# A change to a kernel

A Trainium2 kernel in raw Bass for eight cores. Each change is traced through the code before it is run; then its result is given, and at the end why.

## The inputs

From the reference program:

~~~python
kernel_name = 'mk_flamingo_gated_d4_seqx_r8_6dfb48'
~~~

The reference program's inputs, by name, type and shape, before any split over the cores:

~~~text
x: float32 [4, 512, 128]
ctx_1024: float32 [4, 77, 128]
mask_Bx1xSxS2_if1: int32 [4, 1, 512, 77]
mask_BxS2_bk0: bool [4, 77]
g_xattn: float32 [4]
g_ffn: float32 [4]
L0_xattn_qkv_w: float32 [384, 128]
L0_xattn_qkv_b: float32 [384]
L0_xattn_sa_out_w: float32 [128, 128]
L0_xattn_sa_out_b: float32 [128]
L0_xattn_in_proj_w: float32 [384, 128]
L0_xattn_in_proj_b: float32 [384]
L0_xattn_mha_out_w: float32 [128, 128]
L0_xattn_mha_out_b: float32 [128]
L0_xattn_lin1_w: float32 [512, 128]
L0_xattn_lin1_b: float32 [512]
L0_xattn_lin2_w: float32 [128, 512]
L0_xattn_lin2_b: float32 [128]
L0_xattn_ln1_g: float32 [128]
L0_xattn_ln1_b: float32 [128]
L0_xattn_ln2_g: float32 [128]
L0_xattn_ln2_b: float32 [128]
L0_xattn_ln3_g: float32 [128]
L0_xattn_ln3_b: float32 [128]
L0_ffn_gate_w: float32 [16, 128]
L0_ffn_gate_b: float32 [16]
L0_ffn_We1: float32 [16, 128, 64]
L0_ffn_be1: float32 [16, 64]
L0_ffn_We2: float32 [16, 64, 128]
L0_ffn_be2: float32 [16, 128]
L0_ffn_We3: float32 [16, 128, 64]
L0_ffn_be3: float32 [16, 64]
L0_ffn_ws1: float32 [128, 128]
L0_ffn_bs1: float32 [128]
L0_ffn_ws2: float32 [128, 128]
L0_ffn_bs2: float32 [128]
L0_ffn_ws3: float32 [128, 128]
L0_ffn_bs3: float32 [128]
L1_xattn_Wv: float32 [8, 8]
L1_xattn_Wk: float32 [8, 8]
L1_xattn_Wq: float32 [8, 8]
L1_xattn_Wo: float32 [128, 128]
L1_xattn_bo: float32 [128]
L1_ffn_gate_w: float32 [8, 128]
L1_ffn_gate_b: float32 [8]
L1_ffn_W1: float32 [8, 128, 512]
L1_ffn_b1: float32 [8, 512]
L1_ffn_W2: float32 [8, 512, 128]
L1_ffn_b2: float32 [8, 128]
L2_xattn_ln_x_w: float32 [128]
L2_xattn_ln_x_b: float32 [128]
L2_xattn_ln_l_w: float32 [128]
L2_xattn_ln_l_b: float32 [128]
L2_xattn_Wq: float32 [128, 512]
L2_xattn_Wkv: float32 [128, 1024]
L2_xattn_q_scale: float32 [64]
L2_xattn_k_scale: float32 [64]
L2_xattn_Wo: float32 [512, 128]
L2_xattn_ln_o_w: float32 [128]
L2_xattn_ln_o_b: float32 [128]
L2_ffn_gate_w: float32 [8, 128]
L2_ffn_expert_bias: float32 [8]
L2_ffn_w1: float32 [8, 128, 352]
L2_ffn_w2: float32 [8, 352, 128]
L2_ffn_w3: float32 [8, 128, 352]
L3_xattn_Wq1: float32 [128, 128]
L3_xattn_Wk1: float32 [128, 128]
L3_xattn_Wv1: float32 [128, 128]
L3_xattn_Wq2: float32 [128, 128]
L3_xattn_Wk2: float32 [128, 128]
L3_xattn_Wv2: float32 [128, 128]
L3_xattn_fc1_w: float32 [128, 128]
L3_xattn_fc1_b: float32 [128]
L3_xattn_fc2_w: float32 [128, 128]
L3_xattn_fc2_b: float32 [128]
L3_xattn_ln1_g: float32 [128]
L3_xattn_ln1_b: float32 [128]
L3_xattn_ln2_g: float32 [128]
L3_xattn_ln2_b: float32 [128]
L3_xattn_ln3_g: float32 [128]
L3_xattn_ln3_b: float32 [128]
L3_ffn_W_fc: float32 [512, 128]
L3_ffn_b_fc: float32 [512]
L3_ffn_A_fc: float32 [16, 128]
L3_ffn_B_fc: float32 [512, 16]
L3_ffn_W_proj: float32 [128, 512]
L3_ffn_b_proj: float32 [128]
L3_ffn_A_proj: float32 [16, 512]
L3_ffn_B_proj: float32 [128, 16]
~~~

## The kernel

This version passes the check below. Parts that the changes do not touch are left out, as marked.

~~~python
from contextlib import ExitStack
import concourse.bass as bass
from concourse import mybir
F32 = mybir.dt.float32
I32 = mybir.dt.int32
U8 = mybir.dt.uint8
U16 = mybir.dt.uint16
BF16 = mybir.dt.bfloat16
ALU = mybir.AluOpType
ACT = mybir.ActivationFunctionType
AX = mybir.AxisListType
P = 128
B, T, S2 = 4, 512, 77
NT = T // P
HALF = T // 2
CORES = 8
J = 2
OWN, OTHER = 0, 1
# ... lines 19 to 39 left out
PAIR_NORMS = ["l0_in", "l0_1", "l0_2", "l0_3", "l0_moe", "l1_in", "l1_moe"]
OWN_NORMS = ["l2_lat", "l2_out", "l2_moe", "l3_in", "l3_1"]
HALF_NORMS = ["l3_2", "l3_3", "l3_ffn"]
def starts(widths):
    out, at = {}, 0
# ... lines 45 to 49 left out
class Order:
    def __init__(self, *pair, own=()):
        self.pair, self.own = list(pair), list(own)
    def __call__(self, name, j=J - 1):
        if name in self.pair:
            return self.pair.index(name) * J + j + 1
        return len(self.pair) * J + self.own.index(name) + 1
# ... lines 57 to 59 left out
    def tag(self, ins):
        ins.then_inc(self.s, 1)
        self.n += 1
# ... lines 63 to 65 left out
    def link(self, ins):
        self.tag(ins)
        self.settle()
def flamingo_kernel(nc, x, ctx_t, ctx_k, attn_mask, key_mask, earlier, half, gates, blocks, cols, rows, consts, picks, own_values,
                    gate16, be2, l1_gate, l2_gate, We1, We2, We3, W1, W2, w1, w2, w3, A_fc, B_fc, A_proj, B_proj, out):
    with ExitStack() as ctx:
# ... lines 72 to 80 left out
        psum = ctx.enter_context(nc.psum_tensor("psum", [P, 8, 512], F32))
        def bank(j, k):
            return psum[:, 4 * j + k, :]
# ... lines 84 to 87 left out
        picks_sb = sb("picks_sb", [P, P + 8 + 8 * P], U16)
# ... lines 89 to 103 left out
        own_values_sb = sb("own_values_sb", [P, 2, 5 * P], U16)
# ... lines 105 to 108 left out
        def blk(name):
            return blocks_sb[:, BLOCKS.index(name), :]
        def col(name):
            i = COLS.index(name)
            return cols_sb[:, i:i + 1]
# ... lines 114 to 124 left out
        FA = [sb(f"FA{j}", [P, T]) for j in range(J)]
        FB = [sb(f"FB{j}", [P, T]) for j in range(J)]
        FC = [sb(f"FC{j}", [P, T]) for j in range(J)]
# ... lines 128 to 136 left out
        def take(n, rows_=P):
            a = arena[0:rows_, used[0]:used[0] + n]
            used[0] += n
            assert used[0] <= 15104, used[0]
            return a
# ... lines 142 to 149 left out
        loaded_l0 = sem("loaded_l0")
# ... lines 151 to 159 left out
        ROUNDS = [(0, 1), (B - 1, B - 2)]
# ... lines 161 to 164 left out
        def setup_pe(pe):
# ... lines 166 to 168 left out
            nc.tensor.matmul(psum[:, 1, 0:P], blk("l1_k"), blk("l1_q"), start=True, stop=True).then_inc(fold_prod, 1)
# ... lines 170 to 175 left out
        def setup_dve(dve):
            dve.wait_ge(loaded, 16 * len(FIRST_LOADS))
            nc.vector.tensor_tensor(qk_scale[:, :], col("l2_qs"), col("l2_ks"), ALU.mult).then_inc(setup_most, 1)
# ... lines 179 to 181 left out
            nc.vector.tensor_copy(blk("l1_q"), psum[:, 1, 0:P]).then_inc(folded, 1)
# ... lines 183 to 185 left out
            nc.vector.tensor_tensor(gated_bias[:, 1:2], col("l1_bo"), tg_sb[:, 1:2], ALU.mult).then_inc(folded, 1)
# ... lines 187 to 195 left out
        def stages_of(r):
            LAST = r == len(ROUNDS) - 1
            def rsem(name):
                return sem(f"{name}_{r}")
            norm_in = rsem("norm_in")
            norm_var = rsem("norm_var")
            norm_rstd = rsem("norm_rstd")
            norm_xn = rsem("norm_xn")
            norm_out = rsem("norm_out")
            norm_T = rsem("norm_T")
# ... lines 206 to 246 left out
            def dve_norm_stats(dve, ch, name, j):
                n = norm_tiles(name)
                dve.wait_ge(norm_in, norm(name, j))
                for t in range(n):
                    ch.tag(nc.vector.bn_stats(stats[j][:, t, :], norm_bank(name, j, 3)[:, t * P:(t + 1) * P]))
                ch.settle()
                for t in range(n):
                    ch.tag(nc.vector.bn_aggr(mv[j][:, t, :], stats[j][:, t, :]))
                ch.settle()
                if name == "l2_lat":
                    ins = nc.vector.tensor_scalar(var[j][:, 0:n], mv[j][:, 0:n, 1], 1.0 + EPS, EPS * EPS,
                                                  ALU.mult, ALU.add)
                else:
                    ins = nc.vector.tensor_scalar(var[j][:, 0:n], mv[j][:, 0:n, 1], EPS, None, ALU.add)
                ins.then_inc(norm_var, 1)
            def dve_norm_scale(dve, name, j):
                dve.wait_ge(norm_rstd, norm(name, j))
                for t in range(norm_tiles(name)):
                    nc.vector.tensor_scalar(XN[j][:, t, :], norm_bank(name, j, 3)[:, t * P:(t + 1) * P],
                                            mv[j][:, t, 0:1], rstd[j][:, t:t + 1],
                                            ALU.subtract, ALU.mult).then_inc(norm_xn, 1)
# ... lines 268 to 272 left out
            def pool_norm(pool, name, lanes=None):
                n = norm_tiles(name)
                for j in lanes or lanes_of(name):
                    pool.wait_ge(norm_var, norm(name, j))
                    nc.gpsimd.tensor_tensor(rstd[j][:, 0:n], var[j][:, 0:n], minus_half[:, 0:n], ALU.pow)\
                        .then_inc(norm_rstd, 1)
            def act_norm(act, name, buf, g=None, b=None, lanes=None):
                for j in lanes or lanes_of(name):
                    act.wait_ge(norm_out, norm(name, j))
                    dst = buf[j][:, :] if name in PAIR_NORMS else buf[OWN][:, tokens(j)]
                    src = norm_bank(name, j, 2)
                    if g is None:
                        ins = nc.scalar.activation(dst, src, ACT.Identity)
                    else:
                        ins = nc.scalar.activation(dst, src, ACT.Identity, bias=col(b), scale=col(g))
                    ins.then_inc(norm_T, 1)
            def first_max(ch, src, oh, mx, first, n, t):
                wide = [P, t, n]
                ch.link(nc.vector.tensor_reduce(mx, src, AX.X, ALU.max))
                ch.link(nc.vector.tensor_tensor(oh, src, mx.unsqueeze(2).to_broadcast(wide), ALU.is_equal))
                ch.link(nc.vector.tensor_tensor(oh, oh, first.unsqueeze(1).to_broadcast(wide), ALU.mult))
                ch.link(nc.vector.tensor_reduce(mx, oh, AX.X, ALU.max))
                ch.link(nc.vector.tensor_tensor(oh, oh, mx.unsqueeze(2).to_broadcast(wide), ALU.is_equal))
# ... lines 296 to 303 stand in the diff
            ctx_flat_made = rsem("ctx_flat_made")
            att_padded = rsem("att_padded")
            HU = 8
            FLAT = HU * S2
            CHUNKS = -(-FLAT // P)
            GROUP = 32
            UNITS_OF = {"l0": 2, "l1": 4}
            HEAD_DIM = {"l0": 16, "l1": 8}
            att_units = {"l0": [(j, t, 0) for j in range(J) for t in range(NT)],
                         "l1": [(j, 2 * tp + s, h) for j in range(J) for tp in range(NT // 2) for h in range(2)
                                for s in range(2)]}
# ... lines 315 to 326 stand in the diff
            k_heads = [take(2 * HU * S2) for _ in range(J)]
            ctx_flat = [take(CHUNKS * P) for _ in range(J)]
            v_flat = [take(CHUNKS * P).rearrange("p (c f) -> p c f", f=P) for _ in range(J)]
            mask_in = [FC[j][:, 0:NT * S2].bitcast(I32) for j in range(J)]
            blocked = [sb(f"blocked{j}", [P, NT * S2], BF16)[:, :] for j in range(J)]
            def flat_values(j):
                return psum[:, 4 * j:4 * j + 2, :].rearrange("p b n -> p (b n)")[:, 4 * P - P:4 * P + 4 * P]
            def pe_keys_values(j, keys, values):
                nc.tensor.matmul(bank(j, 0)[:, 0:S2], keys, ctxT[j][:, :], start=True, stop=True)
                for c in range(CHUNKS):
                    last = nc.tensor.matmul(flat_values(j)[:, c * P:(c + 1) * P], ctx_flat[j][:, c * P:(c + 1) * P],
                                            values, start=True, stop=True)
                return last
            def dve_own_values(j, layer):
                own = own_values_sb[:, ("l0", "l1").index(layer), :].bitcast(BF16)
                return nc.vector.tensor_tensor(v_flat[j].rearrange("p c f -> p (c f)"), flat_values(j), own, ALU.mult)
            def group_parts(layer, group):
# ... lines 344 to 351 stand in the diff
                return psum[:, 4:6, :].rearrange("p b n -> p (b n)")[:, 0:CHUNKS * P]
            def by_head(w):
# ... lines 354 to 379 stand in the diff
                        last = nc.tensor.transpose(turned_chunks()[:, c * P:(c + 1) * P],
                                                   weights[u % RING][:, c * P:(c + 1) * P], ident)
                    last.then_inc(att_turned, 1)
                def outputs_of(b):
                    j, t, _ = units[ub * b]
                    pe.wait_ge(att_moved, base + ub * (b + 1))
                    parts_of = [group_parts(layer, g) for g in range(P // GROUP)]
                    for i in range(max(len(chunks) for _, chunks in parts_of)):
                        for g, (half, chunks) in enumerate(parts_of):
                            if i < len(chunks):
                                rows_ = slice(g * GROUP, (g + 1) * GROUP)
                                w = weights_t[(b * ub // 2 + half) % 4]
                                last = nc.tensor.matmul(psum[rows_, 6 + j, t * P:(t + 2) * P],
                                                        v_flat[j][:, chunks[i], rows_], w[:, chunks[i], :],
# ... lines 394 to 416 stand in the diff
                if second_norm:
                    second_norm()
                for n in range(1, RING - 1):
                    exps(n)
                for n in range(len(units)):
                    u, g, s = base + n, n // 2, n % 2
                    if n + RING - 1 < len(units):
                        exps(n + RING - 1)
                    act.wait_ge(att_turned, u + 1)
                    if g >= 4:
                        act.wait_ge(att_pv, base + 2 * (g - 4) + 2)
                    nc.scalar.activation(weights_t[g % 4][:, :, s * P:(s + 1) * P],
                                         turned_chunks().rearrange("p (c q) -> p c q", q=P), ACT.Copy).then_inc(att_moved, 1)
                    if n in meanwhile:
# ... lines 431 to 482 stand in the diff
                for j in range(J):
                    pe_norm_in(pe, "l0_in", j, XT[j][:, :], 0 if r == 0 else None)
                if r == 0:
                    setup_pe(pe)
                    pe_keep_warm(bank(1, 2), 4)
                    setup_spread_pe(pe)
                    pe.wait_ge(setup_most, 3)
                for j in range(J):
                    pe_norm_out(pe, "l0_in", j)
                pe.wait_ge(folded, 1)
                for j in range(J):
                    pe.wait_ge(norm_T, norm("l0_in", j))
                    nc.tensor.matmul(bank(j, 3), blk("l0_v"), FA[j][:, :], start=True, stop=True).then_inc(l0_prod, 1)
                for j in range(J):
                    pe.wait_ge(l0_dve, l0_d("r1", j))
                    pe_norm_in(pe, "l0_1", j, FC[j][:, :], warm=2)
                pe.wait_ge(ctx_flat_made, J)
                pe.wait_ge(loaded_l0, 16 * len(L0_LOADS))
                for j in range(J):
                    pe_keys_values(j, blk("l0_k"), blk("l0_mv")).then_inc(l0_prod, 1)
                for j in range(J):
                    pe_norm_out(pe, "l0_1", j)
                for j in range(J):
                    pe.wait_ge(norm_T, norm("l0_1", j))
                    nc.tensor.matmul(bank(j, 3), blk("l0_q"), FA[j][:, :], start=True, stop=True).then_inc(l0_prod, 1)
                pe.wait_ge(l0_act, l0_a("q", 0))
# ... lines 509 to 515 stand in the diff
                    pe_norm_in(pe, "l0_2", j, FB[j][:, :])
                for j in range(J):
                    pe_norm_out(pe, "l0_2", j)
                for j in range(J):
                    pe.wait_ge(norm_T, norm("l0_2", j))
                    for c in range(4):
                        last = nc.tensor.matmul(bank(j, c), blk(f"l0_up{c}"), FA[j][:, :], start=True, stop=True)
                    last.then_inc(l0_prod, 1)
                for j in range(J):
                    pe.wait_ge(l0_act, l0_a("up", j))
# ... lines 526 to 529 left out
                for j in range(J):
                    pe.wait_ge(l0_dve, l0_d("r3", j))
                    pe_norm_in(pe, "l0_3", j, FB[j][:, :])
                for j in range(J):
                    pe_norm_out(pe, "l0_3", j)
            def l0_attn_act(act):
                act_norm(act, "l0_in", FA)
                for j in range(J):
                    act.wait_ge(l0_prod, l0_p("kv", j))
                    nc.scalar.activation(k_feat[j], bank(j, 0)[:, 0:S2], ACT.Identity, bias=col("l0_bk"))\
                        .then_inc(l0_act, 1)
                act_norm(act, "l0_1", FA, "ln1_g", "ln1_b")
                for j in range(J):
# ... lines 543 to 551 stand in the diff
                    for c in range(4):
                        last = nc.scalar.activation(hidden[j][:, c * T:(c + 1) * T], bank(j, c), ACT.Relu,
                                                    bias=col(f"l0_bup{c}"))
                    last.then_inc(l0_act, 1)
                act_norm(act, "l0_3", FA, "ln3_g", "ln3_b")
            def l0_attn_dve(dve, ch):
                for j in range(J):
                    dve_norm_stats(dve, ch, "l0_in", j)
                if r == 0:
# ... lines 561 to 569 left out
                for j in range(J):
                    dve.wait_ge(l0_prod, l0_p("sa", j))
                    nc.vector.scalar_tensor_tensor(FC[j][:, :], bank(j, 3), col("l0_bo"), FA[j][:, :],
                                                   ALU.add, ALU.add).then_inc(l0_dve, 1)
                dve_norm(dve, ch, "l0_1")
                def keys_values(j):
                    dve.wait_ge(l0_act, l0_a("k", j))
                    ch.tag(dve_own_values(j, "l0"))
                    nc.vector.tensor_tensor(k_heads[j][:, 0:HU * S2].rearrange("p (h s) -> p h s", s=S2),
                                            k_feat[j].unsqueeze(1).to_broadcast([P, HU, S2]),
# ... lines 580 to 588 stand in the diff
                for j in range(J):
                    dve.wait_ge(l0_prod, l0_p("down", j))
                    nc.vector.scalar_tensor_tensor(FB[j][:, :], bank(j, 0), col("l0_bdown"), FA[j][:, :],
                                                   ALU.add, ALU.add).then_inc(l0_dve, 1)
                dve_norm(dve, ch, "l0_3")
                for j in range(J):
                    dve.wait_ge(norm_T, norm("l0_3", j))
                    nc.vector.scalar_tensor_tensor(XT[j][:, :], FA[j][:, :], tg_sb[:, 0:1], XT[j][:, :],
                                                   ALU.mult, ALU.add).then_inc(x_new, 1)
            def l0_attn_pool(pool):
                pool_norm(pool, "l0_in")
                pool.wait_ge(ctx_in, 16 * 2 * J * (r + 1))
                for j in range(J):
                    nc.gpsimd.memset(ctx_flat[j][:, FLAT:], 0.0)
                    nc.gpsimd.tensor_copy(by_head(ctx_flat[j][:, 0:FLAT]),
                                          ctxT[j][:, :].unsqueeze(1).to_broadcast([P, HU, S2])).then_inc(ctx_flat_made, 1)
# ... lines 605 to 608 left out
            route_e = rsem("route_e")
            route_x = rsem("route_x")
# ... lines 611 to 630 left out
            def route_centre(ch, name, logits, n, js=PAIR):
# ... lines 632 to 636 left out
                for j, s in zip(js, src):
                    nc.vector.tensor_tensor(logit[j][:, :, 0:n], s, route_max[j].unsqueeze(2).to_broadcast(wide),
                                            ALU.subtract).then_inc(route_e, 1)
# ... lines 640 to 693 left out
            PAIRS = 8
            l0m_prod = rsem("l0m_prod")
            l0m_p = Order("gate", "turn", "y")
            l0m_route = rsem("l0m_route")
            l0m_ct = rsem("l0m_ct")
            l0m_early = rsem("l0m_early")
            l0m_pair = rsem("l0m_pair")
            l0m_mid = rsem("l0m_mid")
            l0m_front = rsem("l0m_front")
            l0m_silu = rsem("l0m_silu")
            l0m_hid = rsem("l0m_hid")
            l0m_back = rsem("l0m_back")
            l0m_units = [(p, j) for p in range(PAIRS) for j in range(J)]
            l0m_ahead = l0m_units[:L0_EARLY] + [(PAIRS, j) for j in range(J)]
            def l0_moe_pe(pe):
# ... lines 709 to 714 left out
                for j in range(J):
                    pe.wait_ge(norm_T, norm("l0_moe", j))
                    pe_logits(pe, bank(j, 2), FA[j], gate16_sb[:, :], 16).then_inc(l0m_prod, 1)
# ... lines 718 to 724 left out
                for v, (p, j) in enumerate(l0m_ahead):
                    if v == L0_EARLY:
                        for i in range(J):
                            pe.wait_ge(l0m_route, i + 1)
                            pe_turn_combine(pe, bank(i, 2), i, 16).then_inc(l0m_prod, 1)
# ... lines 730 to 732 left out
                for j in range(J):
                    pe.wait_ge(l0m_mid, len(l0m_ahead) - J + j + 1)
                    nc.tensor.matmul(bank(j, 3), blk("l0_s2"), m0_hid[j], start=True, stop=False).then_inc(l0m_back, 1)
# ... lines 736 to 756 left out
                pe_keys_values(0, blk("l1_q"), blk("l1_v")).then_inc(l1_prod, 1)
                back(len(l0m_units) - 1)
            def l0_moe_act(act):
                act_norm(act, "l0_moe", FA)
                route_exp(act, "l0", 16)
                for v, (p, j) in enumerate(l0m_ahead):
                    if v == L0_EARLY:
                        for i in range(J):
                            act.wait_ge(l0m_prod, l0m_p("turn", i))
                            nc.scalar.activation(combine_f[i], turned(bank(i, 2), 16), ACT.Copy)
                            nc.scalar.activation(combine_t[i], turned(bank(i, 2), 16), ACT.Copy).then_inc(l0m_ct, 1)
# ... lines 768 to 771 left out
                    nc.scalar.activation(m0_lin[j], bank(j, 1), ACT.Identity,
                                         bias=col(f"be3_{p}" if p < PAIRS else "bs3")).then_inc(l0m_pair, 1)
                for u, (p, j) in enumerate(l0m_units):
                    if u >= L0_EARLY:
                        act.wait_ge(l0m_front, u + 1)
                        act.wait_ge(l0m_hid, u - J + 1)
                        nc.scalar.activation(m0_gate[j], bank(j, 0), ACT.Silu, bias=col(f"be1_{p}")).then_inc(l0m_silu, 1)
            def l0_moe_dve(dve, ch):
# ... lines 780 to 802 left out
                for u, (p, j) in enumerate(l0m_units):
# ... lines 804 to 815 left out
                    nc.vector.tensor_tensor(m0_hid[j], bank(j, 2), mid, ALU.mult).then_inc(l0m_hid, 1)
                for j in range(J):
                    dve.wait_ge(l0m_back, len(l0m_units) + j + 1)
                    nc.vector.scalar_tensor_tensor(XT[j][:, :], bank(j, 3), tg_sb[:, 4:5], XT[j][:, :],
                                                   ALU.mult, ALU.add).then_inc(x_new, 1)
            def l0_moe_pool(pool):
                pool_norm(pool, "l0_moe")
                for v, (p, j) in enumerate(l0m_ahead):
                    pool.wait_ge(l0m_pair, v + 1)
                    dst = m0_early[v] if p < PAIRS else m0_hid[j]
                    nc.gpsimd.tensor_tensor(dst, m0_gate[j], m0_lin[j], ALU.mult).then_inc(l0m_mid, 1)
# ... lines 827 to 833 stand in the diff
                return eng.tensor_tensor(k_heads[j].rearrange("p (h s) -> p h s", s=S2),
                                         k_feat[j].unsqueeze(1).to_broadcast([P, 16, S2]),
                                         const("heads8").unsqueeze(2).to_broadcast([P, 16, S2]), ALU.mult)
# ... lines 837 to 847 stand in the diff
                                               ALU.mult, ALU.add).then_inc(x_new, 1)
            def l1_attn_pe(pe):
                for j in range(J):
                    pe.wait_ge(x_new, x_blk("l0_moe", j))
                    pe_norm_in(pe, "l1_in", j, XT[j][:, :], warm=12)
                    if j == 0:
                        pe_keys_values(1, blk("l1_q"), blk("l1_v")).then_inc(l1_prod, 1)
                def normed(j):
# ... lines 856 to 858 left out
                    pe.wait_ge(norm_T, norm("l1_in", j))
                    pe.wait_ge(l1_dve, j + 1)
                def second_batch():
                    normed(1)
                    pe.wait_ge(l1_keys, 1)
                normed(0)
                if not LAST:
                    att_pe(pe, "l1", FA, second_batch)
                    for j in range(J):
                        l1_out_pe(pe, j)
                    return
# ... lines 870 to 890 stand in the diff
                def values(j):
                    dve_norm_scale(dve, "l1_in", j)
                    dve.wait_ge(l1_act, l1_a("k", j))
                    return dve_own_values(j, "l1")
                ch.tag(values(0))
                l1_head_keys(nc.vector, 0).then_inc(l1_dve, 1)
                def second_batch():
                    values(1).then_inc(l1_dve, 1)
# ... lines 899 to 906 stand in the diff
            def l1_attn_pool(pool):
# ... lines 908 to 914 stand in the diff
            l1m_p = Order("gate", own=("count", "turn"))
            l1m_route = rsem("l1m_route")
            logits_kept[r] = l1m_route
            l1m_r = Order("logits", own=("chosen", "combine"))
            l1m_ct = sem("l1m_ct")
            l1m_front = sem("l1m_front")
            l1m_act = sem("l1m_act")
            l1m_back = sem("l1m_back")
# ... lines 923 to 930 left out
            before = sb("before", [P, 2, NT + 1, E8])
# ... lines 932 to 944 left out
            def l1_gate_pe(pe):
# ... lines 946 to 951 left out
                for j in PAIR:
                    pe.wait_ge(norm_T, norm("l1_moe", j))
                    pe_logits(pe, route_bank(j), FA[j], l1_gate_sb[:, :], E8).then_inc(l1m_prod, 1)
# ... lines 955 to 958 left out
            def l1_moe_pe(pe):
                pe.wait_ge(loaded_later, 16 * len(LATER_LOADS))
                pe.wait_ge(norm_T, norm("l1_moe", OWN))
                pe_logits(pe, psum[:, 6, :], FA[OWN], l1_gate_sb[:, :], E8).then_inc(l1m_prod, 1)
# ... lines 963 to 997 left out
                pe.wait_ge(x_new, x_blk("l1_attn", OTHER))
# ... lines 999 to 1002 left out
                pe.wait_ge(norm_T, norm("l1_moe", OTHER))
                pe_logits(pe, route_bank(OTHER), FA[OTHER], l1_gate_sb[:, :], E8).then_inc(l1m_prod, 1)
# ... lines 1005 to 1025 left out
            def l1_moe_act(act):
                for e in range(E8):
# ... lines 1028 to 1030 left out
                    for c in range(4):
                        last = nc.scalar.activation(m1_hid[e % 2][:, c * T:(c + 1) * T], psum[:, c, :], ACT.Relu,
                                                    bias=col(f"l1_b1_{e}_{c}"))
# ... lines 1034 to 1038 left out
                    if e == 2:
                        act.wait_ge(route_e, route("l1"))
# ... lines 1041 to 1045 left out
                    if 1 <= e <= EARLY:
                        act.wait_ge(l1m_back, e)
                        nc.scalar.activation(m1_out[e - 1], psum[:, 6 + (e - 1) % 2, :], ACT.Identity,
                                             bias=col(f"l1_b2_{e - 1}")).then_inc(l1m_early, 1)
                    if e == 1:
                        act_norm(act, "l1_moe", FA, lanes=(OTHER,))
            def l1_keep_logits(dve, j, dst_bank):
                dve.wait_ge(l1m_prod, l1m_p("gate", j))
                at = ROUNDS[r][j] * NT
# ... lines 1055 to 1061 left out
            def l1_moe_dve(dve, ch):
# ... lines 1063 to 1073 left out
                nc.vector.tensor_tensor(l, l, m.unsqueeze(2).to_broadcast(wide), ALU.subtract).then_inc(route_e, 1)
                dve.wait_ge(route_x, route("l1"))
# ... lines 1076 to 1082 left out
                dve.sem_inc(l1m_route, 1)
# ... lines 1084 to 1107 left out
                for e in range(E8):
# ... lines 1109 to 1114 left out
                    dst = FB[j][:, :] if e == 0 else m1_part[e % 2]
# ... lines 1116 to 1141 left out
            EXPS = 6
# ... lines 1143 to 1200 left out
            def l2_attn_pe(pe):
                j = OWN
                for h in range(2):
                    pe.wait_ge(x_new, x_blk("l1_moe", h))
# ... lines 1205 to 1255 left out
                def scores(m):
                    p, kc = m // KC, m % KC
                    if kc == 0 and p >= 1:
                        pe.wait_ge(l2_qt, p + 1)
                    for e in range(2):
                        if m >= 2:
                            pe.wait_ge(l2_e, 2 * (m - 2) + e + 1)
                        else:
                            pe.wait_ge(l2_qt, 2 * m + e + 1)
                        r = slice(HD * e, HD * e + HD)
                        nc.tensor.matmul(psum[0:key_rows(kc), 2 * (m % 2) + e, :], k_t[r, p, key_cols(kc)], q_t[r, p, :],
                                         start=True, stop=True).then_inc(l2_s, 1)
# ... lines 1268 to 1315 left out
            def l2_attn_act(act):
                j = OWN
                act.wait_ge(cn_out, 1)
                nc.scalar.activation(kv_ctx[:, :], psum[:, 5, 0:S2], ACT.Identity, bias=col("l2_xb"),
                                     scale=col("l2_xg")).then_inc(cn_T, 1)
# ... lines 1321 to 1349 left out
                for n in range(2 * STEPS):
# ... lines 1351 to 1353 left out
                    if n >= EXPS:
                        before = n - EXPS
                        act.wait_ge(l2_o, before + 1)
                        act.wait_ge(l2_added, added(before // (2 * KC), before // 2 % KC, before % 2))
# ... lines 1358 to 1360 left out
                    nc.scalar.activation(p_t[n % EXPS][0:k, :], psum[0:k, n % 4, :], ACT.Exp,
                                         bias=shift[:, :] if kc < 4 else shift_ctx[:, :],
                                         scale=k_inv[0:k, kc, h:h + 1]).then_inc(l2_e, 1)
                for h in range(2):
                    act.wait_ge(l2_y, h + 1)
                    nc.scalar.activation(FA[j][:, tokens(h)], projected(h), ACT.Copy).then_inc(l2_yT, 1)
# ... lines 1367 to 1376 left out
            def context_norm_end(dve):
                dve.wait_ge(cn_rstd, 1)
                nc.vector.tensor_scalar(ctx_tok[:, :], ctx_tok[:, :], ctx_mv[:, 0:1], ctx_rstd[:, :],
                                        ALU.subtract, ALU.mult).then_inc(cn_xn, 1)
            def l2_attn_dve(dve, ch):
                j = OWN
                dve_norm(dve, ch, "l2_lat")
                for t in range(NT):
                    dve.wait_ge(l2_qsq, t + 1)
                    nc.vector.tensor_reduce(q_len[:, t, :], q_sq[t % 2].rearrange("p (h d) -> p h d", d=HD),
                                            AX.X, ALU.add).then_inc(l2_qred, 1)
# ... lines 1388 to 1405 left out
                nc.vector.reciprocal(k_inv[0:S2, 4, :], k_inv[0:S2, 4, :]).then_inc(l2_kscale, 1)
# ... lines 1407 to 1519 left out
            def l2_moe_pe(pe):
# ... lines 1521 to 1527 left out
                pe_logits(pe, psum[:, 4, :], FA[j], l2_gate_sb[:, :], E8).then_inc(l2m_prod, 1)
# ... lines 1529 to 1538 left out
                def front(n):
# ... lines 1540 to 1545 left out
                    at = slice(c * P, c * P + m)
# ... lines 1547 to 1570 left out
            def l2_moe_act(act):
# ... lines 1572 to 1576 left out
                nc.scalar.activation(combine_t[j][0:3 * E8, :], turned(psum[:, 5, :], E8), ACT.Copy).then_inc(l2m_ct, 1)
# ... lines 1578 to 1583 left out
            def l2_moe_dve(dve, ch):
# ... lines 1585 to 1594 left out
                def scale_input(e):
# ... lines 1596 to 1598 left out
                    nc.vector.tensor_tensor(m2_x[e % 2], psum[:, 4 + e % 2, :], FA[j][:, :], ALU.mult).then_inc(l2m_x, 1)
# ... lines 1600 to 1667 left out
            def l3_attn_pe(pe):
# ... lines 1669 to 1690 left out
                def scores(t):
                    if t >= 2:
                        pe.wait_ge(s3_exp, t - 1)
                    k = (t + 1) * P
                    dst, identity = psum[:, t % 2, :], picks_sb[:, 0:P].bitcast(BF16)
                    nc.tensor.matmul(dst[:, 0:k], identity, hidden_keys[:, 0:k], start=True, stop=False)
                    nc.tensor.matmul(dst[:, t * P:k], identity, later_keys, start=False, stop=False)
                    nc.tensor.matmul(dst[:, 0:k], fb[:, t * P:k], fc[:, 0:k], start=False, stop=True).then_inc(s3_score, 1)
# ... lines 1699 to 1739 left out
                nc.tensor.matmul(mine_bank[1][:, 0:1], blk("l3_q2"), token0, start=True, stop=True).then_inc(l3_prod, 1)
# ... lines 1741 to 1755 left out
                nc.tensor.matmul(mine_bank[0], blk("l3_f1"), fa[:, MINE], start=True, stop=True).then_inc(l3_prod, 1)
# ... lines 1757 to 1803 left out
            def l3_attn_dve(dve, ch):
# ... lines 1805 to 1819 left out
                def centre(t):
                    dve.wait_ge(s3_score, t + 1)
                    if t >= 3:
                        dve.wait_ge(s3_exp, t - 2)
                    ch.link(nc.vector.tensor_reduce(s3_m[t % 3], psum[:, t % 2, 0:(t + 1) * P], AX.X, ALU.max))
                    nc.vector.tensor_scalar(s3_m[t % 3], s3_m[t % 3], -INV_SQRT8, None, ALU.mult).then_inc(s3_max, 1)
# ... lines 1826 to 1944 left out
        L0_LOADS = [block_loads("l0_q", "l1_q"), (own_values_sb[:, :, :], own_values), block_loads("l1_v", "l2_q0")]
# ... lines 1946 to 1963 left out
        SP, PE, ACTIVATION, DVE, POOL = range(5)
# ... lines 1965 to 2064 left out
def kernel(**inputs):
# ... lines 2066 to 2089 left out
    for core in range(CORES):
        own = core * B // CORES
# ... lines 2092 to 2106 left out
~~~

## The check

Each version is built for the chip and then run in the instruction-level simulator with its race detector on. The run must end, and the outputs must be finite and agree with the reference within bounds. A version can fail by a data race, a semaphore race, a deadlock, NaN or inf, wrong values, a read of memory that it has not written, or a refusal by the build. The simulator fills memory that was never written with NaN and refuses most reads of bytes that still belong to an earlier tile.

## Change 1, to the kernel above

~~~diff
--- before.py
+++ after.py
@@ -296,8 +296,6 @@
             att_scores = rsem("att_scores")
             att_centred = rsem("att_centred")
             att_exps = rsem("att_exps")
-            att_inv = rsem("att_inv")
-            att_normed = rsem("att_normed")
             att_turned = rsem("att_turned")
             att_moved = rsem("att_moved")
             att_pv = rsem("att_pv")
@@ -315,12 +313,14 @@
             att_base = {"l0": 0, "l1": len(att_units["l0"])}
             used[0] = 0
             RING = 4
+            SUM_LAG = 5
+            att_slot = {"l0": 0, "l1": len(att_units["l0"]) + SUM_LAG}
             weights = [take(CHUNKS * P) for _ in range(RING)]
             weights_t = [take(CHUNKS * 2 * P).rearrange("p (c q) -> p c q", q=2 * P) for _ in range(4)]
             k_feat = [take(S2) for _ in range(J)]
             row_max = [take(HU) for _ in range(RING)]
-            row_sum = [take(HU) for _ in range(RING)]
-            row_inv = [take(HU) for _ in range(RING)]
+            recips = [take(T) for _ in range(J)]
+            own_ones = take(CHUNKS * P).rearrange("p (c f) -> p c f", f=P)
             ATT_END = used[0]
             KEPT = 15104 - J * (2 * HU * S2 + 2 * CHUNKS * P)
             used[0] = max(ATT_END, KEPT)
@@ -344,8 +344,15 @@
                 wide = GROUP // HEAD_DIM[layer] * S2
                 half, g = (0, group) if layer == "l0" else divmod(group, 2)
                 return half, range(g * wide // P, ((g + 1) * wide - 1) // P + 1)
-            def score_banks(u):
-                return psum[:, 2 * (u % 2):2 * (u % 2) + 2, 0:4 * S2].rearrange("p b (h s) -> p b h s", s=S2)
+            def score_banks(slot):
+                return psum[:, 2 * (slot % 2):2 * (slot % 2) + 2, 0:4 * S2].rearrange("p b (h s) -> p b h s", s=S2)
+            def sums_of(layer, slot):
+                n, units = slot - SUM_LAG, att_units[layer]
+                if n < 0 or (layer == "l1" and units[n][2] == 0):
+                    return []
+                return [n] if layer == "l0" else [n - 2, n]
+            def spread_sums(slot):
+                return psum[:, 2 * (slot % 2), 4 * S2:4 * S2 + P]
             def by_bank(w):
                 return w.rearrange("p (b h s) -> p b h s", b=2, s=S2)
             def turned_chunks():
@@ -354,26 +361,48 @@
                 return w.rearrange("p (h s) -> p h s", s=S2)
             def att_pe(pe, layer, Q, second_batch, meanwhile={}):
                 units, base, ub = att_units[layer], att_base[layer], UNITS_OF[layer]
+                def slot(n):
+                    if n >= 2:
+                        pe.wait_ge(att_centred, att_slot[layer] + n - 1)
+                    for m in sums_of(layer, n):
+                        last = sums(n, m)
+                    if n < len(units):
+                        last = scores(n)
+                    elif not sums_of(layer, n):
+                        return
+                    last.then_inc(att_scores, 1)
+                def sums(n, m):
+                    half = units[m][2]
+                    pe.wait_ge(att_moved, base + m + 1)
+                    parts_of = [(g, group_parts(layer, g)) for g in range(P // GROUP)]
+                    parts_of = [(g, chunks) for g, (of, chunks) in parts_of if layer == "l0" or of == half]
+                    w, at = weights_t[(base + m) // 2 % 4], slice(m % 2 * P, (m % 2 + 1) * P)
+                    for i in range(max(len(chunks) for _, chunks in parts_of)):
+                        for g, chunks in parts_of:
+                            if i < len(chunks):
+                                rows_ = slice(g * GROUP, (g + 1) * GROUP)
+                                last = nc.tensor.matmul(spread_sums(n)[rows_, :], own_ones[:, chunks[i], rows_],
+                                                        w[:, chunks[i], at], start=(i == 0), stop=(i == len(chunks) - 1))
+                    return last
                 def scores(n):
                     j, t, half = units[n]
-                    u = base + n
                     if layer == "l0" and n == len(units) // J:
                         pe.wait_ge(l0_act, l0_a("q", 1))
-                    if n >= 2:
-                        pe.wait_ge(att_centred, u - 1)
-                    for q in range(2):
-                        h = half * HU + 4 * q
-                        dst = psum[:, 2 * (u % 2) + q, 0:4 * S2]
-                        if layer == "l1":
-                            nc.tensor.matmul(dst, picks_sb[:, 0:P].bitcast(BF16),
+                    dst = [psum[:, 2 * (n % 2) + q, 0:4 * S2] for q in range(2)]
+                    if layer == "l1":
+                        for q in range(2):
+                            nc.tensor.matmul(dst[q], picks_sb[:, 0:P].bitcast(BF16),
                                              blocked[j][:, t * S2:(t + 1) * S2].unsqueeze(1).to_broadcast([P, 4, S2]),
                                              start=True, stop=False)
-                        last = nc.tensor.matmul(dst, Q[j][:, t * P:(t + 1) * P], k_heads[j][:, h * S2:(h + 4) * S2],
+                    for q in range(2):
+                        h, dim = half * HU + 4 * q, HEAD_DIM[layer]
+                        own = slice(h * dim, (h + 4) * dim)
+                        last = nc.tensor.matmul(dst[q], Q[j][own, t * P:(t + 1) * P], k_heads[j][own, h * S2:(h + 4) * S2],
                                                 start=(layer == "l0"), stop=True)
-                    last.then_inc(att_scores, 1)
+                    return last
                 def turn(n):
                     u = base + n
-                    pe.wait_ge(att_normed, u + 1)
+                    pe.wait_ge(att_exps, u + 1)
                     if n >= 1:
                         pe.wait_ge(att_moved, u)
                     for c in range(CHUNKS):
@@ -394,23 +423,23 @@
                                                         start=(i == 0), stop=(i == len(chunks) - 1))
                     last.then_inc(att_pv, ub)
                 for n in range(RING):
-                    scores(n)
+                    slot(n)
                 second_batch()
                 pe.wait_ge(att_padded, 1 if layer == "l0" else 2)
                 for n in range(len(units)):
-                    if n + RING < len(units):
-                        scores(n + RING)
+                    slot(n + RING)
                     turn(n)
                     if n >= ub and n % ub == 0:
                         outputs_of(n // ub - 1)
                     if n in meanwhile:
                         meanwhile[n]()
+                slot(len(units) + RING)
                 outputs_of(len(units) // ub - 1)
             def att_act(act, layer, scale, second_norm=None, meanwhile={}):
                 units, base = att_units[layer], att_base[layer]
                 def exps(n):
                     u = base + n
-                    act.wait_ge(att_centred, u + 1)
+                    act.wait_ge(att_centred, att_slot[layer] + n + 1)
                     w = weights[u % RING][:, 0:FLAT]
                     nc.scalar.activation(w, w, ACT.Exp, scale=scale).then_inc(att_exps, 1)
                 exps(0)
@@ -431,52 +460,58 @@
                         meanwhile[n]()
             def att_dve(dve, ch, layer, second_batch, meanwhile={}):
                 units, base = att_units[layer], att_base[layer]
-                def centre(n):
-                    j, t, half = units[n]
-                    u = base + n
-                    w, m = weights[u % RING][:, 0:FLAT], row_max[u % RING]
-                    s = score_banks(u)
-                    dve.wait_ge(att_scores, u + 1)
-                    if n >= RING:
-                        dve.wait_ge(att_turned, u - RING + 1)
-                    ch.link(nc.vector.tensor_reduce(m.rearrange("p (b h) -> p b h", b=2), s, AX.X, ALU.max))
-                    nc.vector.tensor_tensor(by_bank(w), s, m.rearrange("p (b h) -> p b h", b=2).unsqueeze(3)
-                                            .to_broadcast([P, 2, 4, S2]), ALU.subtract).then_inc(att_centred, 1)
-                centre(0)
-                centre(1)
+                def slot(n):
+                    live = n < len(units)
+                    if not live and not sums_of(layer, n):
+                        dve.sem_inc(att_centred, 1)
+                        return
+                    dve.wait_ge(att_scores, att_slot_count(layer, n))
+                    for m in sums_of(layer, n)[-1:]:
+                        j, t, _ = units[m]
+                        last = nc.vector.reciprocal(recips[j][:, t * P:(t + 1) * P], spread_sums(n))
+                        if live:
+                            ch.tag(last)
+                    if live:
+                        u = base + n
+                        w, m = weights[u % RING][:, 0:FLAT], row_max[u % RING]
+                        s = score_banks(n)
+                        if n >= RING:
+                            dve.wait_ge(att_turned, u - RING + 1)
+                        ch.link(nc.vector.tensor_reduce(m.rearrange("p (b h) -> p b h", b=2), s, AX.X, ALU.max))
+                        last = nc.vector.tensor_tensor(by_bank(w), s, m.rearrange("p (b h) -> p b h", b=2).unsqueeze(3)
+                                                       .to_broadcast([P, 2, 4, S2]), ALU.subtract)
+                    last.then_inc(att_centred, 1)
+                slot(0)
+                slot(1)
                 second_batch()
-                for n in range(len(units)):
-                    u = base + n
-                    if n + 2 < len(units):
-                        centre(n + 2)
-                    dve.wait_ge(att_exps, u + 1)
-                    ch.link(nc.vector.tensor_reduce(row_sum[u % RING], by_head(weights[u % RING][:, 0:FLAT]), AX.X, ALU.add))
-                    if n >= RING:
-                        dve.wait_ge(att_normed, u - RING + 1)
-                    nc.vector.reciprocal(row_inv[u % RING], row_sum[u % RING]).then_inc(att_inv, 1)
+                for n in range(2, len(units) + SUM_LAG):
+                    slot(n)
                     if n in meanwhile:
                         meanwhile[n]()
-            def att_pool(pool, layer, meanwhile={}):
+            def att_slot_count(layer, n):
+                before = att_base[layer] + sum(1 for k in range(len(att_units["l0"]), att_slot["l1"])
+                                               if layer == "l1" and sums_of("l0", k))
+                tail = sum(1 for k in range(len(att_units[layer]), n + 1) if sums_of(layer, k))
+                return before + min(n + 1, len(att_units[layer])) + tail
+            def heads_dve(dve, layer, j):
+                dve.wait_ge(att_pv, att_base[layer] + len(att_units[layer]) // J * (j + 1))
+                dve.wait_ge(att_centred, att_slot[layer] + len(att_units[layer]) // J * (j + 1) + SUM_LAG)
+                return nc.vector.tensor_tensor(FC[j][:, :], psum[:, 6 + j, :], recips[j], ALU.mult)
+            def att_pool(pool, layer):
+                own = own_values_sb[:, ("l0", "l1").index(layer), :].bitcast(BF16)
+                pool.wait_ge(loaded_l0, 16 * len(L0_LOADS))
+                nc.gpsimd.tensor_copy(own_ones.rearrange("p c f -> p (c f)"), own)
                 for u in range(RING):
                     last = nc.gpsimd.memset(weights[u][:, FLAT:], 0.0)
                 last.then_inc(att_padded, 1)
-                for u in range(att_base[layer], att_base[layer] + len(att_units[layer])):
-                    pool.wait_ge(att_inv, u + 1)
-                    w = by_head(weights[u % RING][:, 0:FLAT])
-                    nc.gpsimd.tensor_tensor(w, w, row_inv[u % RING].unsqueeze(2).to_broadcast([P, HU, S2]), ALU.mult)\
-                        .then_inc(att_normed, 1)
-                    if u - att_base[layer] in meanwhile:
-                        meanwhile[u - att_base[layer]]()
-            def att_halves(layer):
-                return att_base[layer] + len(att_units[layer])
             x_new = rsem("x_new")
             x_blk = Order("l0_attn", "l0_moe", "l1_attn", "l1_moe", "l2_attn", "l2_moe", own=("l3_attn", "l3_ffn"))
             l0_prod = rsem("l0_prod")
             l0_p = Order("sa", "kv", "q", "mo", "up", "down")
             l0_act = rsem("l0_act")
-            l0_a = Order("k", "q", "ca", "up")
+            l0_a = Order("k", "q", "up")
             l0_dve = rsem("l0_dve")
-            l0_d = Order("r1", "kv", "r2", "r3")
+            l0_d = Order("r1", "kv", "ca", "r2", "r3")
             used[0] = 0
             hidden = [take(4 * T) for _ in range(J)]
             def l0_attn_pe(pe):
@@ -509,7 +544,9 @@
                 pe.wait_ge(l0_dve, l0_d("kv", 0))
                 att_pe(pe, "l0", FB, lambda: pe.wait_ge(l0_dve, l0_d("kv", 1)))
                 for j in range(J):
-                    pe.wait_ge(l0_act, l0_a("ca", j))
+                    pe.wait_ge(l0_dve, l0_d("ca", j))
+                    if r == 0 and j == 0:
+                        nc.tensor.matmul(bank(0, 3)[:, 0:1], blk("l0_mo"), col("l0_bmv"), start=True, stop=True)
                     nc.tensor.matmul(bank(j, 2), blk("l0_mo"), FC[j][:, :], start=True, stop=True).then_inc(l0_prod, 1)
                 for j in range(J):
                     pe.wait_ge(l0_dve, l0_d("r2", j))
@@ -543,9 +580,6 @@
                     act.wait_ge(l0_prod, l0_p("q", j))
                     nc.scalar.activation(FB[j][:, :], bank(j, 3), ACT.Identity, bias=col("l0_bq")).then_inc(l0_act, 1)
                 att_act(act, "l0", 0.25)
-                for j in range(J):
-                    act.wait_ge(att_pv, att_halves("l0"))
-                    nc.scalar.activation(FC[j][:, :], psum[:, 6 + j, :], ACT.Identity, bias=col("l0_bmv")).then_inc(l0_act, 1)
                 act_norm(act, "l0_2", FA, "ln2_g", "ln2_b")
                 for j in range(J):
                     act.wait_ge(l0_prod, l0_p("up", j))
@@ -580,9 +614,13 @@
                                             const("heads16").unsqueeze(2).to_broadcast([P, HU, S2]), ALU.mult)\
                         .then_inc(l0_dve, 1)
                 keys_values(0)
-                att_dve(dve, ch, "l0", lambda: keys_values(1))
+                att_dve(dve, ch, "l0", lambda: keys_values(1),
+                        {len(att_units["l0"]) // J + SUM_LAG: lambda: heads_dve(dve, "l0", 0).then_inc(l0_dve, 1)})
+                heads_dve(dve, "l0", 1).then_inc(l0_dve, 1)
                 for j in range(J):
                     dve.wait_ge(l0_prod, l0_p("mo", j))
+                    if r == 0 and j == 0:
+                        ch.link(nc.vector.tensor_tensor(col("l0_bmo"), bank(0, 3)[:, 0:1], col("l0_bmo"), ALU.add))
                     nc.vector.scalar_tensor_tensor(FB[j][:, :], bank(j, 2), col("l0_bmo"), FA[j][:, :],
                                                    ALU.add, ALU.add).then_inc(l0_dve, 1)
                 dve_norm(dve, ch, "l0_2")
@@ -827,7 +865,7 @@
             l1_prod = rsem("l1_prod")
             l1_p = Order("kv", "o")
             l1_act = rsem("l1_act")
-            l1_a = Order("k", "ca")
+            l1_a = Order("k")
             l1_dve = rsem("l1_dve")
             l1_keys = rsem("l1_keys")
             def l1_head_keys(eng, j):
@@ -837,11 +875,8 @@
             def l1_out_bank(j):
                 return psum[:, 4, :] if LAST and j == OTHER else bank(j, 2) if not LAST else psum[:, 6, :]
             def l1_out_pe(pe, j):
-                pe.wait_ge(l1_act, l1_a("ca", j))
+                pe.wait_ge(l1_dve, J + j + 1)
                 nc.tensor.matmul(l1_out_bank(j), blk("l1_o"), FC[j][:, :], start=True, stop=True).then_inc(l1_prod, 1)
-            def l1_heads_act(act, j):
-                act.wait_ge(att_pv, att_base["l1"] + len(att_units["l1"]) // J * (j + 1))
-                nc.scalar.activation(FC[j][:, :], psum[:, 6 + j, :], ACT.Copy).then_inc(l1_act, 1)
             def l1_add_dve(dve, j):
                 dve.wait_ge(l1_prod, l1_p("o", j))
                 nc.vector.scalar_tensor_tensor(XT[j][:, :], l1_out_bank(j), tg_sb[:, 1:2], XT[j][:, :],
@@ -870,21 +905,16 @@
                 def own_norm_in():
                     pe.wait_ge(x_new, x_blk("l1_attn", OWN))
                     pe_norm_in(pe, "l1_moe", OWN, XT[OWN][:, :])
-                att_pe(pe, "l1", FA, second_batch, {10: lambda: l1_out_pe(pe, OWN), 12: own_norm_in,
+                att_pe(pe, "l1", FA, second_batch, {11: lambda: l1_out_pe(pe, OWN), 13: own_norm_in,
                                                     15: lambda: pe_norm_out(pe, "l1_moe", OWN)})
             def l1_attn_act(act):
                 for j in range(J):
                     act.wait_ge(l1_prod, l1_p("kv", j))
                     nc.scalar.activation(k_feat[j], bank(j, 0)[:, 0:S2], ACT.Copy).then_inc(l1_act, 1)
                 act_norm(act, "l1_in", FA, lanes=(0,))
-                att_act(act, "l1", 1.0 / float(P) ** 0.5, lambda: act_norm(act, "l1_in", FA, lanes=(1,)),
-                        {9: lambda: l1_heads_act(act, OWN)} if LAST else {})
+                att_act(act, "l1", 1.0 / float(P) ** 0.5, lambda: act_norm(act, "l1_in", FA, lanes=(1,)),)
                 if LAST:
-                    l1_heads_act(act, OTHER)
                     act_norm(act, "l1_moe", FA, lanes=(OWN,))
-                else:
-                    for j in range(J):
-                        l1_heads_act(act, j)
             def l1_attn_dve(dve, ch):
                 for j in range(J):
                     dve_norm_stats(dve, ch, "l1_in", j)
@@ -899,8 +929,11 @@
                     for j in range(J):
                         ch.tag(nc.vector.tensor_scalar(XT[j][:, :], XT[j][:, :], gated_bias[:, 1:2], None, ALU.add))
                 att_dve(dve, ch, "l1", second_batch,
-                        {11: lambda: l1_add_dve(dve, OWN), 13: lambda: dve_norm_stats(dve, ch, "l1_moe", OWN),
-                         14: lambda: dve_norm_scale(dve, "l1_moe", OWN)} if LAST else {})
+                        {13: lambda: heads_dve(dve, "l1", 0).then_inc(l1_dve, 1)} | (
+                            {15: lambda: l1_add_dve(dve, OWN),
+                         17: lambda: dve_norm_stats(dve, ch, "l1_moe", OWN),
+                         19: lambda: dve_norm_scale(dve, "l1_moe", OWN)} if LAST else {}))
+                heads_dve(dve, "l1", 1).then_inc(l1_dve, 1)
                 if not LAST:
                     for j in range(J):
                         l1_add_dve(dve, j)
@@ -908,7 +941,9 @@
                 pool_norm(pool, "l1_in")
                 pool.wait_ge(l1_act, l1_a("k", 1))
                 l1_head_keys(nc.gpsimd, 1).then_inc(l1_keys, 1)
-                att_pool(pool, "l1", {13: lambda: pool_norm(pool, "l1_moe", (OWN,))} if LAST else {})
+                att_pool(pool, "l1")
+                if LAST:
+                    pool_norm(pool, "l1_moe", (OWN,))
             E8 = 8
             EARLY = 7
             l1m_prod = rsem("l1m_prod")
~~~

### Trace

1. Hunks in order.
- Semaphores `att_inv`, `att_normed` go.
- Arena: `row_sum`, `row_inv` go; `recips` and `own_ones` come; `SUM_LAG = 5` and `att_slot` are added.
- `score_banks` is indexed by slot; `sums_of` and `spread_sums` (bank 0 or 2, columns 308 to 435) are added.
- `att_pe`: `slot`, `sums`, scores with fewer contraction rows, `turn` waits on `att_exps`, an extra final slot.
- `att_act`: the `att_centred` threshold moves.
- `att_dve`: slots, reciprocals from PSUM, `dve.sem_inc` on empty slots; `att_slot_count` and `heads_dve` are added.
- `att_pool`: copies `own_ones`, no per-unit multiply.
- `l0_a`, `l0_d`, `l1_a` change; the FC write moves from ScalarE to VectorE.
- `l0_bmo` absorbs `l0_bmv` by a one-column matmul in round 0.
- The `l1` meanwhile positions move.

2. Arena space. FLAT = 616 and CHUNKS = 5. The takes are weights 2560, weights_t 5120 (7680), k_feat 154 (7834), row_max 32 (7866), recips 1024 (8890), own_ones 640 (9530). KEPT = 15104 - 5024 = 10080, above 9530. The kept tensors do not move.

3. Who writes `own_ones` before the first `sums`? Pool copies it and then does the memsets; the last one increments `att_padded`. PE waits for `att_padded` before its loop. Slots 0 to 4 have no sums, and slot 5 comes at loop n = 1. Pool's queue is strict FIFO and each core serves its own partitions, so the pad count covers the copy. `loaded_l0` guards the source. The host contents of `own_values` are left out, so whether its entries are exactly one cannot be read.

4. Sum layouts. In l0, `wide` = 154, giving chunks 0-1, 1-2, 2-3, 3-4 for the four 32-row groups. Each group writes its own quadrant, so its `start` clears only its own bits. In l1, slot 8 has n = 3 and sums [1, 3], the two halves of the same t. `base` = 8 gives `(base + m) // 2 % 4` the same slot as ScalarE's `g % 4`. The layout agrees.

5. Could ScalarE overwrite `weights_t` before a sum reads it? ScalarE waits for `att_pv` of group g-4. In l0, loop n = 2 issues `slot(6)` (sum of unit 1) and then `outputs_of(0)`. In l1, n = 4 issues `slot(8)` with sums [1, 3] and then `outputs_of(0)`. PE matmuls complete in program order, so `att_pv` covers the sums.

6. Counts. In l0, slots 0 to 12 each give one `att_scores` and one `att_centred`, total 13 each. `att_slot["l1"]` = 8 + 5 = 13, and `before` = 8 + 5 = 13. In l1 there are 21 slots; 17 and 18 are empty (units 12 and 13 have half 0). `att_centred` ends at 34, equal to `heads_dve(1)`'s 13 + 16 + 5. The l0 value for j = 0 is 9, which is slots 0 to 8, and unit 3 is summed in slot 8. These close numerically.

7. The empty slots raise a second question. Slot 16 ends in `last.then_inc(att_centred, 1)` on a reciprocal, and slot 17 directly runs `dve.sem_inc(att_centred, 1)`. The Trainium skill's PSUM page says a sequencer-only increment can fire while an earlier engine instruction is in flight. PE's slot 18 waits for 13 + 17 = 30, which should mean slots 0 to 16, but slots 0 to 15 plus slot 17's increment could meet it. Slot 18 issues nothing. Slot 20 needs 32, which still implies slot 16. How `sem_inc` lowers is not printed, so this stays possible.

8. Score row slices. In l0, rows 0-63 go to one bank and 64-127 to the other; Q and `k_heads` have equal starts. In l1 the starts are 0, 32, 64, 96 with 32 rows. The two score matmuls of a slot use different banks. In l1 the mask matmul with `start=True` precedes each bank's score with `start=False`. The sums complete before the scores clear their bits, and data outside the scores' columns is kept, so the sums survive.

9. DVE progress. In l1 the meanwhile at 13 waits for `att_pv` 16, given by `outputs_of(1)` at PE n = 8. PE n = 11 waits for `l1_dve` 3, given after DVE slot 13, whose scores go out at PE n = 9. No cycle appears in these waits.

10. Bias fold. `blk("l0_mo")` times `col("l0_bmv")` goes to bank 3 column 0. The last scores in bank 3 are slot 7's, and PE slot 12 has waited for slot 10, so that read is over. DVE updates `col("l0_bmo")` with `ch.link` before its use. The dtype of `cols_sb` is left out, so operand legality there cannot be read. The algebra holds, since the bias passes through the projection.

11. What follows the tail slots in l0? PE's loop n = 7 issues `slot(11)`: the sum of unit 6 into `spread_sums(11)`, that is `psum[:, 2 * (11 % 2), ...]`, bank 2, columns 308 to 435. DVE's slot 11 reads it with `nc.vector.reciprocal(recips[j]..., spread_sums(n))`. Then PE runs `slot(12)`, waiting for `att_centred` >= 11, which is slots 0 to 10. Its sum is in bank 0 and waits for `att_moved` 8. `outputs_of(3)` waits for `att_moved` 8 only.

12. PE then runs `pe.wait_ge(l0_dve, l0_d("ca", j))` with j = 0: pair index 2, value 5. That increment comes from the meanwhile at 4 + 5 = 9, after DVE slot 9 and before slots 10, 11 and 12. The next full matmul is `nc.tensor.matmul(bank(j, 2), blk("l0_mo"), FC[j][:, :], ...)`, and bank(0, 2) is `psum[:, 2, :]`, all 512 columns. It overwrites the columns that DVE's slot 11 reciprocal reads.

13. Does another path order them? `att_moved` 8 comes from ScalarE, which waited for `att_turned` 8 from PE and earlier for `att_exps`, whose newest DVE input is slot 7. `att_pv` is PE's own. No wait that PE passes implies DVE slot 11; `l0_dve` 6 would, but PE asks for it only at j = 1. The write and read of bank 2 are unordered. The removed ScalarE step had waited for all of `att_pv`, and bank 2 then held only scores already centred.

14. The same shape recurs in l1 of round 0. `slot(19)` puts a sum in bank 2, `slot(20)` waits only for slots 0 to 18, and `l1_out_pe(pe, 0)` waits for `l1_dve` 3, given after slot 13. It then writes `bank(0, 2)`. In the last round OWN uses bank 6, already read by `heads_dve(0)`.

15. Weighing. The arithmetic, space and wait cycles close. The missing order on PSUM bank 2 is in the printed lines, is met in round 0's first attention, and needs no particular hidden line. In time PE usually arrives later, so values would probably be right, but a detector that asks for an ordering should report it. The `sem_inc` ambiguity comes later and is less sure. The forecast is a data race between the `l0_mo` matmul and the slot 11 reciprocal.

Verdict before the run: it fails with a data race (chance of passing: 17 in 100).

### Result

The version failed with a data race.

~~~text
PsumBankConflict: PSUM bank conflict (core 0): PE WRITE(psum) and the earlier DVE READ(psum) both use PSUM bank 2, partitions 0-31, and nothing orders them: the earlier instruction is DVE instruction #92 and engine PE is only synchronized with DVE instructions through #91.
Prior Instruction I-4212 : DVE Reciprocal wait:S[att_scores_0]>=12 out=[dt.float32@arena_set+8634:[[15104, 128], [1, 128]]] in=[dt.float32@psum_set+1332:[[4096, 128], [1, 128]]]  update:S[att_centred_0]++1
Current Instruction I-647 :  PE Matmult out=[dt.float32@psum_set+1024:[[4096, 128], [1, 512]]] in=[dt.float32@FC0_set:[[512, 128], [1, 512]], dt.float32@blocks_sb_set+640:[[6784, 128], [1, 128]]] start_tensor_calc=True stop_tensor_calc=True tile_size=(128, 128) tile_position=(0, 0)  update:S[l0_prod_0]++1
~~~

## Trying a fix

Steps 11 to 14 found it: PE I-647 writes bank(0, 2); DVE #92, I-4212, is slot 11's reciprocal, and #91 is slot 10's work. Waiting at the end of `att_pe` also covers slots 19 and 20, in both rounds. Step 7's early `sem_inc` gets its own wait.

~~~diff
--- before.py
+++ after.py
@@ -436,4 +436,5 @@
                 slot(len(units) + RING)
                 outputs_of(len(units) // ub - 1)
+                pe.wait_ge(att_centred, att_slot[layer] + len(units) + SUM_LAG)
             def att_act(act, layer, scale, second_norm=None, meanwhile={}):
                 units, base = att_units[layer], att_base[layer]
@@ -464,4 +465,5 @@
                     live = n < len(units)
                     if not live and not sums_of(layer, n):
+                        dve.wait_ge(att_centred, att_slot[layer] + n)
                         dve.sem_inc(att_centred, 1)
                         return
~~~

PE now needs `att_centred` 13 after l0 and 34 after l1, so every tail reciprocal precedes the next bank writes. DVE reaches both counts from work PE has already issued, including the last round's interleaved norm, so no cycle appears. Empty slots 17 and 18 wait for 30 and 31, already promised by DVE. Arena space is unchanged. The left-out bank uses and the dtypes of the bias fold remain the main risk. Chance of passing: 77 in 100.

The patched version passed the check.

The run confirms that waiting for every slot's count at the end of `att_pe` orders the reported pair and cures the fault; nothing was run on a chip. Slots 19 and 20 are closed too. It gives up the overlap of the first `blk("l0_mo")` matmul with slot 12's bank 0 reciprocal, which that write did not need. The wait before `dve.sem_inc` was not tested alone, so its need is unproven.

## Why change 1 failed

A `then_inc` in the middle of VectorE's slot loop covers only what VectorE did before it. `l0_d("ca", 0)` is raised after slot 9 and before slots 10 to 12, so it cannot release bank 2, which slot 11 still reads. Before the change, bank 2 held only scores; each was centred before the `att_pv` count that ScalarE awaited for FC.

By the Trainium skill's PSUM page, a PE write against a VectorE read of one bank and quadrant raises an error and corrupts the read. A chip is exposed whenever the two overlap.

The trace in hindsight. The forecast was right, and steps 11 and 12 with the conclusion of step 13 decided it. One detail in step 13 is false: ScalarE waited "earlier for `att_exps`". ScalarE raises `att_exps`; `exps` waits for `att_centred`, 8 for unit 7, which covers only slots 0 to 7. Step 2's arena sum is confirmed by arena+8634 as far as the start of `recips` (7866): `recips[1]` starts at 8378, and unit 6 adds 256. Step 14's `l1` overwrite of bank 2 was real in the code, though no run reported it; the patched version closes it with the wait for 34. Step 7's doubt about `sem_inc` stays unsettled, because the patched version guards it and no run left it bare past the first fault. The pass shows that the contents of `own_values` in step 3 and the dtype of step 10 do not fail the check. Step 15's "PE usually arrives later" is a guess.

To carry over. When a change adds VectorE reads of a PSUM bank in trailing pipeline slots, compare the last slot that PE's waits cover with the first PE write that reuses the bank afterwards. A semaphore raised in the middle of VectorE's slot loop says nothing about later slots.
